# A change to a kernel

A Trainium2 kernel in raw Bass. Each change is traced through the code before it is run; then its result is given, and at the end why.

## The reference

~~~python
import numpy as np
import jax
import jax.numpy as jnp
def _softmax(x, axis=-1):
    return jax.nn.softmax(x, axis=axis)
def _gelu(x):
    return jax.nn.gelu(x, approximate=True)
def _silu(x):
    return jax.nn.silu(x)
def _sigmoid(x):
    return jax.nn.sigmoid(x)
def _layernorm(x, axis=-1, eps=1e-05):
    m = jnp.mean(x, axis=axis, keepdims=True)
    v = jnp.var(x, axis=axis, keepdims=True)
    return (x - m) / jnp.sqrt(v + eps)
def _scatter_add(tgt, idx, src, axis=0):
    return tgt.at[idx].add(src)
def _segment_sum(src, seg, n):
    return jax.ops.segment_sum(src, seg, n)
kernel_name = 'mk_rec_standalone_d1_rec_r8_6adf0b'
def setup_inputs(seed: int=0):
    np.random.seed(seed)
    _w = jnp.asarray
    def _rec_inputs():
        import jax
        import jax.numpy as jnp
        _rk = jax.random.key(seed)
        r_x = -0.000611745 + 1.00059 * jax.random.normal(jax.random.fold_in(_rk, 1), (512, 39, 64), jnp.float32)
        return r_x
    r_x = _rec_inputs()
    def _L0_rec_setup():
        import jax, jax.numpy as jnp
        import numpy as np
        B, M, D = (1024, 39, 64)
        H1, H2 = (128, 128)
        def _cin_forward(x, Ws):
            x0 = x
            h = x
            outs = []
            for W in Ws:
                h = jnp.einsum('bid,bjd,ijh->bhd', x0, h, W)
                outs.append(h)
            out = jnp.concatenate(outs, axis=1)
            return out.sum(axis=-1)
        key = jax.random.key(seed)
        kx, k0, k1 = jax.random.split(key, 3)
        x = jax.random.normal(kx, (B, M, D), dtype=jnp.float32)
        W0 = jax.random.uniform(k0, (M, M, H1), minval=-0.05, maxval=0.05, dtype=jnp.float32)
        W1 = jax.random.uniform(k1, (M, H1, H2), minval=-0.05, maxval=0.05, dtype=jnp.float32)
        return {'x': x, 'W0': W0, 'W1': W1}
    _L0_rec_all = _L0_rec_setup()
    _L0_rec_in = {k: v for k, v in _L0_rec_all.items() if k in ('W0', 'W1')}
    del _L0_rec_all
    return {'r_x': r_x, 'L0_rec_W0': _L0_rec_in['W0'], 'L0_rec_W1': _L0_rec_in['W1']}
def reference(r_x, L0_rec_W0, L0_rec_W1):
    import jax
    import jax.numpy as jnp
    def _L0_rec_ref(x, W0, W1):
        import jax, jax.numpy as jnp
        import numpy as np
        B, M, D = (1024, 39, 64)
        H1, H2 = (128, 128)
        def _cin_forward(x, Ws):
            x0 = x
            h = x
            outs = []
            for W in Ws:
                h = jnp.einsum('bid,bjd,ijh->bhd', x0, h, W)
                outs.append(h)
            out = jnp.concatenate(outs, axis=1)
            return out.sum(axis=-1)
        return _cin_forward(x, (W0, W1))
    y = _L0_rec_ref(r_x, L0_rec_W0, L0_rec_W1)
    return y
_drawn_inputs = setup_inputs
def setup_inputs(seed=0):
    import zlib
    import numpy as np
    out = dict(_drawn_inputs(seed))
    spreads = {}
    factors = {}
    for name, (base, spread) in spreads.items():
        noise = np.random.default_rng([zlib.crc32(name.encode()), seed]).standard_normal(out[name].shape)
        drawn = base * np.exp(spread * noise) if base else spread * noise
        out[name] = jnp.asarray(drawn.astype(out[name].dtype))
    for name, factor in factors.items():
        out[name] = (out[name] * factor).astype(out[name].dtype)
    return out
~~~

## The kernel

This version passes the check below.

~~~python
from contextlib import ExitStack
from itertools import product as every
import concourse.bass as bass
from concourse import mybir
F32 = mybir.dt.float32
ALU = mybir.AluOpType
FIELDS = 39
BLOCKS = {"P": (0, 7), "Q": (7, 7), "S": (14, 7), "p": (21, 6), "q": (27, 6), "s": (33, 6), "A": (0, 20), "B": (21, 18)}
LONE = 20
WINDOWS = ["PQB", "QBS", "BSP", "pqA", "qAs", "Asp"]
WIDE = 32
LISTED = 115
SINGLES = 10
PAIRED = LISTED - SINGLES
def block(name):
    first, n = BLOCKS[name]
    return list(range(first, first + n))
def window(w):
    return [f for name in WINDOWS[w] for f in block(name)]
ROW_W = [f for name in "pqAsp" + "PQBSP" for f in block(name)]
ROW_D = [f for name in "PQS" for f in block(name) + block(name)[:3]] + [f for name in "pqs" for f in block(name) + block(name)[:2]]
D_B = len(ROW_D)
ROW_D += block("B")
D_SINGLES = len(ROW_D)
ROW_D += block("p")[3:] + block("P") + block("Q") + block("p")[:3] + block("s")[3:] + block("S") + block("q") + block("s")[:4]
WINDOW_AT = [44, 51, 58, 0, 6, 12]
D_AT = {"P": 0, "Q": 10, "S": 20, "p": 30, "q": 38, "s": 46}
D_LONE = 26
TRIANGLES = [(0, 10, 0, "P"), (1, 10, 1, "Q"), (2, 10, 2, "S"), (0, 49, 3, "p"), (3, 10, 4, "q"), (3, 58, 5, "s")]
RECTANGLES = [
    (1, 38, 1, "P", 0, 7, "Q", 0, 7), (1, 87, 1, "Q", 0, 4, "S", 0, 7), (2, 87, 2, "Q", 4, 7, "S", 0, 7),
    (2, 38, 2, "S", 0, 7, "P", 0, 7), (0, 70, 3, "s", 0, 6, "p", 0, 6), (0, 106, 3, "p", 0, 3, "q", 0, 3),
    (3, 31, 4, "p", 3, 6, "q", 0, 6), (3, 49, 4, "p", 0, 3, "q", 3, 6), (3, 79, 5, "q", 0, 6, "s", 0, 6)]
LONE_LISTS = [(0, 38, 0, 0, 11), (2, 108, 2, 11, 18)]
PARTS = [[(0, 0, 49), (3, 49, 115)], [(1, 0, 115)], [(2, 0, 115)], [(4, 0, 58), (5, 58, 115)]]
def run_slot(n, m):
    if 2 * m <= n:
        return m * n
    return (n - m) * n + m
def w0_pairs():
    pairs = [(a, b) for a in block("P") + block("Q") + block("S") for b in block("B")]
    for x, y in ("PQ", "QS", "SP", "pq", "qs", "sp"):
        pairs += [(f, g) for f in block(x) for g in block(y)]
    for x in "PQSpqs":
        n = len(block(x))
        pairs += [(block(x)[j], block(x)[j + m]) for m in range(n) for j in range(n - m)]
    return pairs
W0_PAIRS = w0_pairs()
Y_WIDTH = len(W0_PAIRS)
Y_COLUMN = {frozenset(pair): c for c, pair in enumerate(W0_PAIRS)}
assert Y_WIDTH == FIELDS * (FIELDS + 1) // 2
def affine(at, counts):
    zero = (0,) * len(counts)
    start = at(*zero)
    steps = [at(*(zero[:k] + (1,) + zero[k + 1:])) - start if n > 1 else 0 for k, n in enumerate(counts)]
    for index in every(*(range(n) for n in counts)):
        assert at(*index) == start + sum(s * i for s, i in zip(steps, index))
    return start, list(zip(steps, counts))
def cin_kernel(nc: bass.Bass, x_w: bass.AP, x_d: bass.AP, w0: bass.AP, w1: bass.AP, c1: bass.AP, out: bass.AP):
    P, ALL_PAIRS, W_WORDS = x_w.shape
    D_WORDS = x_d.shape[2]
    HID = w1.shape[2]
    PAIRS = 64
    UNIT = 8
    FOUR = 4
    BATCHES = ALL_PAIRS // PAIRS
    UNITS = ALL_PAIRS // UNIT
    FOURS = ALL_PAIRS // FOUR
    B = 2 * PAIRS
    BANK = 512
    PROD = 4 * LISTED
    PRODS, WS, DS = 2, 2, 3
    WORDS = 56064
    assert B == P == HID == 128 and W_WORDS == len(ROW_W) and D_WORDS == len(ROW_D)
    ctx = ExitStack()
    with ctx:
        def sem(name):
            return ctx.enter_context(nc.semaphore(name))
        arena = ctx.enter_context(nc.sbuf_tensor("arena", [P, WORDS], F32))
        used = [0]
        def take(words):
            at = used[0]
            used[0] += words
            assert used[0] <= WORDS
            return at
        def view(start, *dims, rows=(0, P)):
            ap = [[WORDS, rows[1] - rows[0]]] + [[step, count] for step, count in dims]
            return bass.AP(arena, rows[0] * WORDS + start, ap)
        c0 = take(PAIRED * HID)
        s0 = [take(LISTED * B)]
        prod0 = take(PRODS * UNIT * PROD)
        w_0 = take(WS * UNIT * W_WORDS)
        d_0 = take(DS * UNIT * D_WORDS)
        out_sb0 = take(2 * HID)
        ident0 = take(HID)
        c1_0 = take(SINGLES * HID)
        s0.append(take(LISTED * B))
        y0 = c0
        w1_0 = y0 + FIELDS * Y_WIDTH
        assert prod0 <= w1_0 and w1_0 + FIELDS * HID <= w_0
        z0 = s0[1]
        w0_0, w0_second0 = d_0, w_0
        c1_second0 = d_0 + Y_WIDTH
        assert w0_second0 + Y_WIDTH <= d_0 and c1_second0 + SINGLES * HID <= out_sb0
        banks = [ctx.enter_context(nc.psum_tensor(f"stage{i}", [P, BANK], F32)) for i in range(6)]
        out_ps = [ctx.enter_context(nc.psum_tensor(f"out_ps{i}", [P, BANK], F32)) for i in range(2)]
        RING = len(banks)
        z_zeroed = sem("z_zeroed")
        ident_zeroed = sem("ident_zeroed")
        ident_ready = sem("ident_ready")
        w0_loaded = sem("w0_loaded")
        w0_ready = sem("w0_ready")
        w1_loaded = [sem(f"w1_loaded{i}") for i in range(3)]
        c1_loaded = sem("c1_loaded")
        c1_ready = sem("c1_ready")
        z_copied = sem("z_copied")
        z_begun = sem("z_begun")
        z_ready = sem("z_ready")
        filled = sem("filled")
        emptied = sem("emptied")
        w_loaded = [sem(f"w_loaded{i}") for i in range(WS)]
        d_loaded = [sem(f"d_loaded{i}") for i in range(DS)]
        prod_ready = sem("prod_ready")
        rest_ready = sem("rest_ready")
        singles_ready = sem("singles_ready")
        batch_done = sem("batch_done")
        out_copied = sem("out_copied")
        out_stored = sem("out_stored")
        W1_PIECES = [(0, 6), (6, 18), (18, FIELDS)]
        Y_PARTS = [(0, Y_WIDTH // 2), (Y_WIDTH // 2, Y_WIDTH)]
        Y_BANKS = FIELDS * len(Y_PARTS)
        Y_BANKS_OF = {x: (block(x)[-1] + 1) * len(Y_PARTS) for x in "PQSpqs"}
        TURNS = [(k, min(FOUR, PAIRED - k)) for k in range(0, PAIRED, FOUR)]
        SETUP_BANKS = Y_BANKS + len(TURNS)
        def filled_through_unit(u):
            return SETUP_BANKS + UNIT // FOUR * (u + 1)
        def emptied_through_four(q):
            return SETUP_BANKS + 2 * (q + 1)
        def y_at(f, a, b):
            return y0 + f * Y_WIDTH + Y_COLUMN[frozenset((a, b))]
        def z_at(column, w, slot, i):
            return z0 + (slot - SINGLES) * B + WIDE * column + window(w).index(i)
        def triangle_runs():
            for column, slot, w, x in TRIANGLES:
                fields = block(x)
                for m in range(len(fields)):
                    for part in WINDOWS[w]:
                        yield column, slot + run_slot(len(fields), m), w, x, fields, m, part
        NOT_MET = {("QS", 1, "Q"), ("QS", 2, "P"), ("SP", 2, "S"), ("sp", 3, "q"), ("pq", 3, "p"), ("pq", 4, "s")}
        block_ = ctx.enter_context(nc.Block())
        @block_.gpsimd
        def _(pool):
            nc.gpsimd.memset(view(z0, (1, PAIRED * B)), 0.0).then_inc(z_zeroed, 1)
            ident = view(ident0, (1, HID))
            nc.gpsimd.memset(ident, 0.0).then_inc(ident_zeroed, 1)
            pool.wait_ge(ident_zeroed, 1)
            nc.gpsimd.affine_select(out=ident, in_=ident, compare_op=ALU.not_equal, fill=1.0, base=0,
                                    pattern=[[-1, HID]], channel_multiplier=1).then_inc(ident_ready, 1)
            pool.wait_ge(z_zeroed, 1)
            def own_term(counts, z, y):
                to, to_axes = affine(z, counts)
                at, axes = affine(y, counts)
                return nc.gpsimd.tensor_copy(view(to, *to_axes), view(at, *axes))
            def within_block(letter):
                for column, slot, w, x, fields, m, part in triangle_runs():
                    if part == x == letter:
                        own_term((len(fields) - m, len(fields)),
                                 lambda j, c: z_at(column, w, slot + j, fields[c]),
                                 lambda j, c: y_at(fields[c], fields[j], fields[j + m]))
            def with_second_block(letter):
                for column, slot, w, x, x0, x1, y, g0, g1 in RECTANGLES:
                    if x != letter:
                        continue
                    f, g, n = block(x)[x0:x1], block(y), g1 - g0
                    for m in range(len(g) - g0):
                        done = own_term((x1 - x0, min(g1, len(g) - m) - g0),
                                        lambda a, b: z_at(column, w, slot + a * n + b, g[g0 + b + m]),
                                        lambda a, b: y_at(f[a], g[g0 + b], g[g0 + b + m]))
                return done
            def with_lone():
                for column, slot, w, b0, b1 in LONE_LISTS:
                    for x, y in ("pp", "pq", "ps", "qq", "qs", "ss"):
                        f = [b for b in block(x) if b0 <= b - 21 < b1]
                        if not f:
                            continue
                        at, i = slot + f[0] - 21 - b0, block(y)
                        if x != y:
                            own_term((len(f), len(i)), lambda j, c: z_at(column, w, at + j, i[c]),
                                     lambda j, c: y_at(LONE, f[j], i[c]))
                            continue
                        for m in range(i[-1] - f[0] + 1):
                            own_term((min(len(f), i[-1] - f[0] + 1 - m),), lambda j: z_at(column, w, at + j, f[j] + m),
                                     lambda j: y_at(LONE, f[j], f[j] + m))
            for letter in "PQSpqs":
                pool.wait_ge(emptied, Y_BANKS_OF[letter])
                within_block(letter)
                if letter == "S":
                    with_lone()
                with_second_block(letter).then_inc(z_copied, 1)
            for u in range(UNITS):
                pool.wait_ge(d_loaded[u % DS], 16 * (u // DS + 1))
                if u < PRODS:
                    pool.wait_ge(z_ready, 1)
                else:
                    pool.wait_ge(filled, filled_through_unit(u - PRODS))
                d, to = d_0 + u % DS * UNIT * D_WORDS, prod0 + u % PRODS * UNIT * PROD
                for column, slot, w, x in TRIANGLES:
                    n, x_at = len(block(x)), d + D_AT[x]
                    if n % 2 == 0:
                        nc.gpsimd.tensor_tensor(view(to + column * LISTED + slot + n * n // 2, (PROD, UNIT), (1, n // 2)),
                                                view(x_at, (D_WORDS, UNIT), (1, n // 2)),
                                                view(x_at + n // 2, (D_WORDS, UNIT), (1, n // 2)), ALU.mult)
                for column, slot, w, b0, b1 in LONE_LISTS:
                    done = nc.gpsimd.tensor_tensor(view(to + column * LISTED + slot, (PROD, UNIT), (1, b1 - b0)),
                                                   view(d + D_B + b0, (D_WORDS, UNIT), (1, b1 - b0)),
                                                   view(d + D_LONE, (D_WORDS, UNIT), (0, b1 - b0)), ALU.mult)
                done.then_inc(rest_ready, 1)
        @block_.sync
        def _(sp):
            sp.dma_start(view(w0_0, (1, Y_WIDTH)), w0[0]).then_inc(w0_loaded, 16)
            sp.dma_start(view(w0_second0, (1, Y_WIDTH)), w0[1]).then_inc(w0_loaded, 16)
            for i, (f0, f1) in enumerate(W1_PIECES):
                sp.dma_start(view(w1_0 + f0 * HID, (HID, f1 - f0), (1, HID)), w1[:, f0:f1, :])\
                    .then_inc(w1_loaded[i], 16)
            sp.dma_start(view(c1_0, (1, SINGLES * HID)), c1[0]).then_inc(c1_loaded, 16)
            sp.dma_start(view(c1_second0, (1, SINGLES * HID)), c1[1]).then_inc(c1_loaded, 16)
            def load_windows(u):
                if u >= WS:
                    sp.wait_ge(filled, filled_through_unit(u - WS))
                sp.dma_start(view(w_0 + u % WS * UNIT * W_WORDS, (W_WORDS, UNIT), (1, W_WORDS)),
                             x_w[:, u * UNIT:(u + 1) * UNIT, :]).then_inc(w_loaded[u % WS], 16)
            def load_listed(u):
                if u >= DS:
                    sp.wait_ge(prod_ready, u - DS + 1)
                    sp.wait_ge(rest_ready, u - DS + 1)
                    sp.wait_ge(singles_ready, u - DS + 1)
                sp.dma_start(view(d_0 + u % DS * UNIT * D_WORDS, (D_WORDS, UNIT), (1, D_WORDS)),
                             x_d[:, u * UNIT:(u + 1) * UNIT, :]).then_inc(d_loaded[u % DS], 16)
            sp.wait_ge(w0_ready, 1)
            for u in range(WS):
                load_windows(u)
            sp.wait_ge(filled, Y_BANKS)
            sp.wait_ge(c1_ready, 1)
            for u in range(DS):
                load_listed(u)
            for u in range(WS, UNITS):
                if u + 1 < UNITS and u + 1 >= DS:
                    load_listed(u + 1)
                load_windows(u)
        @block_.vector
        def _(dve):
            def add(counts, z, first, second):
                to, to_axes = affine(z, counts)
                a, a_axes = affine(first, counts)
                b, b_axes = affine(second, counts)
                return nc.vector.tensor_tensor(view(to, *to_axes), view(a, *a_axes), view(b, *b_axes), ALU.add)
            def rectangles():
                for column, slot, w, x, x0, x1, y, g0, g1 in RECTANGLES:
                    for part in WINDOWS[w]:
                        if part != y and (x + y, w, part) not in NOT_MET:
                            yield column, slot, w, x + y, block(x)[x0:x1], block(y)[g0:g1], part
            def mixed_of_rectangles(pairs):
                for column, slot, w, xy, f, g, part in rectangles():
                    if xy in pairs:
                        i = block(part)
                        add((len(f), len(g), len(i)), lambda a, b, c: z_at(column, w, slot + a * len(g) + b, i[c]),
                            lambda a, b, c: y_at(f[a], g[b], i[c]), lambda a, b, c: y_at(g[b], f[a], i[c]))
            def own_of_rectangles(pairs, letters):
                for column, slot, w, xy, f, g, part in rectangles():
                    for letter in "pqs" if part == "B" else part:
                        if xy in pairs and letter in letters:
                            i = block(letter)
                            def z(a, b, c):
                                return z_at(column, w, slot + a * len(g) + b, i[c])
                            add((len(f), len(g), len(i)), z, z, lambda a, b, c: y_at(i[c], f[a], g[b]))
            def mixed_of_triangles(x0, part0):
                for column, slot, w, x, fields, m, part in triangle_runs():
                    if x == x0 and part == part0 and m:
                        i = block(part)
                        done = add((len(fields) - m, len(i)), lambda j, c: z_at(column, w, slot + j, i[c]),
                                   lambda j, c: y_at(fields[j], fields[j + m], i[c]),
                                   lambda j, c: y_at(fields[j + m], fields[j], i[c]))
                return done
            def own_of_triangles(x0, part0):
                for column, slot, w, x, fields, m, part in triangle_runs():
                    if x == x0 and part == part0:
                        i = block(part)
                        def z(j, c):
                            return z_at(column, w, slot + j, i[c])
                        add((len(fields) - m, len(i)), z,
                            z if m else lambda j, c: y_at(fields[j], fields[j], i[c]),
                            lambda j, c: y_at(i[c], fields[j], fields[j + m]))
            def own_of_sevens(letter):
                i = block(letter)
                for m in range(7):
                    slot = SINGLES + run_slot(7, m)
                    def z(x, j, c):
                        return z_at(x, x, slot + j, i[c])
                    add((3, 7 - m, len(i)), z, z if m else lambda x, j, c: y_at(7 * x + j, 7 * x + j, i[c]),
                        lambda x, j, c: y_at(i[c], 7 * x + j, 7 * x + j + m))
            def own_of_second_block(xy):
                for column, slot, w, x, x0, x1, y, g0, g1 in RECTANGLES:
                    if x + y == xy:
                        f, g, i, n = block(x)[x0:x1], block(y)[g0:g1], block(y), g1 - g0
                        def z(a, b, c):
                            return z_at(column, w, slot + a * n + b, i[c])
                        done = add((x1 - x0, n, len(i)), z, z, lambda a, b, c: y_at(i[c], f[a], g[b]))
                return done
            def own_of_lone(letter):
                i = block(letter)
                for column, slot, w, b0, b1 in LONE_LISTS:
                    def z(b, c):
                        return z_at(column, w, slot + b, i[c])
                    add((b1 - b0, len(i)), z, z, lambda b, c: y_at(i[c], 21 + b0 + b, LONE))
            def products(u):
                dve.wait_ge(d_loaded[u % DS], 16 * (u // DS + 1))
                if u >= PRODS:
                    dve.wait_ge(filled, filled_through_unit(u - PRODS))
                d, to = d_0 + u % DS * UNIT * D_WORDS, prod0 + u % PRODS * UNIT * PROD
                D, T = (D_WORDS, UNIT), (PROD, UNIT)
                mult = nc.vector.tensor_tensor
                for column, slot, w, x in TRIANGLES:
                    n, at, x_at = len(block(x)), to + column * LISTED + slot, d + D_AT[x]
                    whole = (n + 1) // 2
                    mult(view(at, T, (n, whole), (1, n)), view(x_at, D, (0, whole), (1, n)),
                         view(x_at, D, (1, whole), (1, n)), ALU.mult)
                for column, slot, w, x, x0, x1, y, g0, g1 in RECTANGLES:
                    done = mult(view(to + column * LISTED + slot, T, (g1 - g0, x1 - x0), (1, g1 - g0)),
                                view(d + D_AT[x] + x0, D, (1, x1 - x0), (0, g1 - g0)),
                                view(d + D_AT[y] + g0, D, (0, x1 - x0), (1, g1 - g0)), ALU.mult)
                done.then_inc(prod_ready, 1)
            dve.wait_ge(w0_loaded, 32)
            w0_all = view(w0_0, (1, Y_WIDTH))
            nc.vector.tensor_tensor(w0_all, w0_all, view(w0_second0, (1, Y_WIDTH)), ALU.add).then_inc(w0_ready, 1)
            dve.wait_ge(c1_loaded, 32)
            c1_all = view(c1_0, (1, SINGLES * HID))
            nc.vector.tensor_tensor(c1_all, c1_all, view(c1_second0, (1, SINGLES * HID)), ALU.add).then_inc(c1_ready, 1)
            dve.wait_ge(z_zeroed, 1)
            SEVENS = ("PQ", "QS", "SP")
            dve.wait_ge(emptied, Y_BANKS_OF["P"])
            mixed_of_triangles("P", "B")
            mixed_of_triangles("P", "Q").then_inc(z_begun, 1)
            dve.wait_ge(emptied, Y_BANKS_OF["Q"])
            mixed_of_rectangles(("PQ",))
            mixed_of_triangles("Q", "B")
            mixed_of_triangles("Q", "S").then_inc(z_begun, 1)
            dve.wait_ge(z_begun, 1)
            own_of_triangles("P", "Q")
            dve.wait_ge(z_copied, 1)
            own_of_second_block("PQ")
            dve.wait_ge(emptied, Y_BANKS_OF["S"])
            mixed_of_rectangles(("QS", "SP"))
            mixed_of_triangles("S", "B")
            mixed_of_triangles("S", "P").then_inc(z_begun, 1)
            dve.wait_ge(z_begun, 3)
            own_of_rectangles(("PQ",), "S")
            own_of_triangles("Q", "S")
            own_of_triangles("S", "P")
            dve.wait_ge(z_copied, 2)
            own_of_second_block("QS")
            dve.wait_ge(emptied, Y_BANKS_OF["p"])
            own_of_rectangles(SEVENS, "p")
            own_of_sevens("p")
            mixed_of_triangles("p", "q")
            mixed_of_triangles("p", "A").then_inc(z_begun, 1)
            dve.wait_ge(z_begun, 4)
            own_of_triangles("p", "A")
            dve.wait_ge(z_copied, 3)
            own_of_second_block("SP")
            own_of_lone("p")
            dve.wait_ge(emptied, Y_BANKS_OF["q"])
            own_of_rectangles(SEVENS, "q")
            own_of_sevens("q")
            own_of_triangles("p", "q")
            mixed_of_rectangles(("pq",))
            mixed_of_triangles("q", "s")
            mixed_of_triangles("q", "A").then_inc(z_begun, 1)
            dve.wait_ge(z_begun, 5)
            own_of_rectangles(("pq",), "A")
            own_of_triangles("q", "A")
            own_of_lone("q")
            dve.wait_ge(z_copied, 4)
            own_of_second_block("pq")
            dve.wait_ge(emptied, Y_BANKS_OF["s"])
            own_of_rectangles(SEVENS, "s")
            own_of_sevens("s")
            own_of_triangles("q", "s")
            own_of_lone("s")
            mixed_of_rectangles(("qs", "sp"))
            mixed_of_triangles("s", "p")
            mixed_of_triangles("s", "A").then_inc(z_begun, 1)
            dve.wait_ge(z_begun, 6)
            own_of_rectangles(("qs", "sp"), "Ap")
            own_of_triangles("s", "A")
            own_of_triangles("s", "p")
            dve.wait_ge(z_copied, 5)
            own_of_second_block("qs")
            dve.wait_ge(z_copied, 6)
            own_of_second_block("sp").then_inc(z_ready, 1)
            dve.wait_ge(z_ready, 1)
            for u in range(UNITS):
                products(u)
        @block_.scalar
        def _(act):
            g = 0
            for f in range(FIELDS):
                for a, b in Y_PARTS:
                    act.wait_ge(filled, g + 1)
                    nc.scalar.copy(view(y0 + f * Y_WIDTH + a, (1, b - a)), banks[g % RING][:, 0:b - a]).then_inc(emptied, 1)
                    g += 1
            for k, n in TURNS:
                act.wait_ge(filled, g + 1)
                nc.scalar.copy(view(c0 + k * HID, (1, n * HID)), banks[g % RING][:, 0:n * HID]).then_inc(emptied, 1)
                g += 1
            def take_out(n):
                act.wait_ge(batch_done, n + 1)
                if n >= 1:
                    act.wait_ge(out_stored, 16 * n)
                nc.scalar.copy(view(out_sb0, (1, 2 * HID)), out_ps[n % 2][:, 0:2 * HID]).then_inc(out_copied, 1)
                act.wait_ge(out_copied, n + 1)
                act.dma_start(out[n * B:(n + 1) * B, :], view(out_sb0, (1, 2 * HID))).then_inc(out_stored, 16)
            def singles(u):
                act.wait_ge(d_loaded[u % DS], 16 * (u // DS + 1))
                nc.scalar.copy(view(prod0 + u % PRODS * UNIT * PROD, (PROD, UNIT), (LISTED, 4), (1, SINGLES)),
                               view(d_0 + u % DS * UNIT * D_WORDS + D_SINGLES, (D_WORDS, UNIT), (SINGLES, 4), (1, SINGLES)))\
                    .then_inc(singles_ready, 1)
            act.wait_ge(z_ready, 1)
            for u in range(PRODS):
                singles(u)
            for q in range(FOURS):
                n, t = divmod(q * FOUR, PAIRS)
                act.wait_ge(filled, SETUP_BANKS + q + 1)
                for s in range(2):
                    nc.scalar.copy(view(s0[n % 2] + s * PAIRS + t, (B, LISTED), (1, FOUR)),
                                   banks[2 * (q % 2) + s][:, 0:LISTED * FOUR].rearrange("p (n b) -> p n b", b=FOUR))\
                        .then_inc(emptied, 1)
                u = (q + 1) * FOUR // UNIT - 1
                if (q + 1) * FOUR % UNIT == 0 and u + PRODS < UNITS:
                    singles(u + PRODS)
                if t == PAIRS - FOUR and n >= 1:
                    take_out(n - 1)
            take_out(BATCHES - 1)
            act.wait_ge(out_stored, 16 * BATCHES)
        @block_.tensor
        def _(pe):
            def claim(g):
                if g >= RING:
                    pe.wait_ge(emptied, g - RING + 1)
                return banks[g % RING]
            g = 0
            pe.wait_ge(w0_ready, 1)
            for f in range(FIELDS):
                for i, (f0, _) in enumerate(W1_PIECES):
                    if f == f0:
                        pe.wait_ge(w1_loaded[i], 16)
                for a, b in Y_PARTS:
                    nc.tensor.matmul(claim(g)[:, 0:b - a], view(w1_0 + f * HID, (1, HID)), view(w0_0 + a, (1, b - a)),
                                     start=True, stop=True).then_inc(filled, 1)
                    g += 1
            pe.wait_ge(ident_ready, 1)
            pe.wait_ge(z_ready, 1)
            for k, n in TURNS:
                bank = claim(g)
                for m in range(n):
                    done = nc.tensor.transpose(bank[:, m * HID:(m + 1) * HID], view(z0 + (k + m) * B, (1, B)),
                                               view(ident0, (1, HID)))
                done.then_inc(filled, 1)
                g += 1
            ORDER = [(0, 0), (3, 0), (0, 1), (3, 1), (1, 0), (2, 0)]
            def sum_four(unit_place, half, four_place):
                for r in range(FOUR):
                    t = half * FOUR + r
                    for column, part in ORDER:
                        w, a, b = PARTS[column][part]
                        for s in range(2):
                            rows = (s * P // 2, (s + 1) * P // 2)
                            done = nc.tensor.matmul(
                                banks[2 * four_place + s][WIDE * column:WIDE * (column + 1), 0:LISTED * FOUR]
                                .rearrange("p (n b) -> p b n", b=FOUR)[:, r, a:b],
                                view(w_0 + (unit_place * UNIT + t) * W_WORDS + WINDOW_AT[w], (1, WIDE), rows=rows),
                                view(prod0 + (unit_place * UNIT + t) * PROD + column * LISTED + a, (1, b - a), rows=rows),
                                start=True, stop=True)
                done.then_inc(filled, 1)
            def weigh(n, k):
                if k == 0:
                    pe.wait_ge(emptied, emptied_through_four((n + 1) * PAIRS // FOUR - 1))
                    if n == 0:
                        pe.wait_ge(c1_ready, 1)
                    if n >= 2:
                        pe.wait_ge(out_copied, n - 1)
                if k < SINGLES:
                    weights, to = view(c1_0 + k * HID, (1, HID)), out_ps[n % 2][:, 0:HID]
                else:
                    weights, to = view(c0 + (k - SINGLES) * HID, (1, HID)), out_ps[n % 2][:, HID:2 * HID]
                done = nc.tensor.matmul(to, view(s0[n % 2] + k * B, (1, B)), weights, start=k == 0, stop=k == LISTED - 1,
                                        skip_group_check=True)
                if k == LISTED - 1:
                    done.then_inc(batch_done, 1)
            IN_BATCH = PAIRS // UNIT
            pe.wait_ge(emptied, SETUP_BANKS)
            with pe.register("w_wanted") as w_wanted, pe.register("unit_wanted") as unit_wanted, \
                    pe.register("banks_wanted") as banks_wanted:
                pe.reg_mov(w_wanted, 16)
                pe.reg_mov(unit_wanted, 1)
                pe.reg_mov(banks_wanted, emptied_through_four(-2))
                with pe.Fori(0, IN_BATCH // PRODS):
                    for v in range(PRODS):
                        pe.wait_ge(w_loaded[v], w_wanted)
                        pe.wait_ge(prod_ready, unit_wanted)
                        pe.wait_ge(rest_ready, unit_wanted)
                        pe.wait_ge(singles_ready, unit_wanted)
                        pe.reg_add(unit_wanted, unit_wanted, 1)
                        for half in range(2):
                            pe.wait_ge(emptied, banks_wanted)
                            pe.reg_add(banks_wanted, banks_wanted, 2)
                            sum_four(v, half, half)
                    pe.reg_add(w_wanted, w_wanted, 16)
            for u in range(IN_BATCH, UNITS):
                pe.wait_ge(w_loaded[u % WS], 16 * (u // WS + 1))
                pe.wait_ge(prod_ready, u + 1)
                pe.wait_ge(rest_ready, u + 1)
                pe.wait_ge(singles_ready, u + 1)
                for half in range(2):
                    pe.wait_ge(emptied, emptied_through_four(2 * u + half - 2))
                    sum_four(u % PRODS, half, half)
                n, v = divmod(u, IN_BATCH)
                for k in range(v * LISTED // IN_BATCH, (v + 1) * LISTED // IN_BATCH):
                    weigh(n - 1, k)
            for k in range(LISTED):
                weigh(BATCHES - 1, k)
def kernel(r_x, L0_rec_W0, L0_rec_W1):
    import numpy as _np
    import concourse.bacc as _bacc
    from concourse import mybir as _mybir
    from concourse.bass_utils import run_bass_kernel_spmd as _run
    x, w0, w1 = (_np.asarray(a) for a in (r_x, L0_rec_W0, L0_rec_W1))
    batch, fields, dim = x.shape
    hid = w0.shape[2]
    f32 = _np.float32
    by_row = x.reshape(batch // 128, 2, 64, fields, dim).transpose(1, 4, 0, 2, 3).reshape(2 * dim, batch // 2, fields)
    lists = _np.zeros((2, hid, Y_WIDTH), f32)
    for c, (f, g) in enumerate(W0_PAIRS):
        lists[0, :, c] = w0[f, g]
        if f != g:
            lists[1, :, c] = w0[g, f]
    c1, met = _np.zeros((2, 128, SINGLES, hid), f32), set()
    for column in range(4):
        w = PARTS[column][0][0]
        for slot in range(SINGLES):
            f = ROW_D[D_SINGLES + column * SINGLES + slot]
            for row, i in enumerate(window(w)):
                if frozenset((f, i)) not in met:
                    met.add(frozenset((f, i)))
                    c1[0, WIDE * column + row, slot] = w0[f, i]
                    if f != i:
                        c1[1, WIDE * column + row, slot] = w0[i, f]
    assert len(met) == fields * (fields + 1) // 2
    laid_out = (("x_w", by_row[:, :, ROW_W]), ("x_d", by_row[:, :, ROW_D]), ("w0", lists),
                ("w1", w1.transpose(1, 0, 2)), ("c1", c1.reshape(2, 128, -1)))
    nc = _bacc.Bacc("TRN2", target_bir_lowering=False, num_devices=1, dynamic_dma_scratch_size=4096)
    arrays, args = {}, []
    for name, a in laid_out:
        a = _np.ascontiguousarray(a)
        arrays[f"in_{name}"] = a
        args.append(nc.dram_tensor(f"in_{name}", a.shape, _mybir.dt.from_np(a.dtype), kind="ExternalInput").ap())
    out_shape = (batch, w0.shape[2] + w1.shape[2])
    args.append(nc.dram_tensor("out", out_shape, _mybir.dt.float32, kind="ExternalOutput").ap())
    cin_kernel(nc, *args)
    r = _run(nc, [arrays], core_ids=[0])
    return r.results[0]["out"]
~~~

## The check

Each version is built for the chip and then run in the instruction-level simulator with its race detector on. The run must end, and the outputs must be finite and agree with the reference within bounds. A version can fail by a data race, a semaphore race, a deadlock, NaN or inf, wrong values, a read of memory that it has not written, or a refusal by the build. The simulator fills memory that was never written with NaN and refuses most reads of bytes that still belong to an earlier tile.

## Change 1, to the kernel above

~~~diff
--- before.py
+++ after.py
@@ -69,8 +69,13 @@
     B = 2 * PAIRS
     BANK = 512
     PROD = 4 * LISTED
-    PRODS, WS, DS = 2, 2, 3
-    WORDS = 56064
+    PRODS, WS, DS = 2, 2, 2
+    IN_BATCH = PAIRS // UNIT
+    EACH = PAIRED // IN_BATCH
+    HALVES = [(0, EACH // 2), (EACH // 2, EACH)]
+    REST = LISTED - IN_BATCH * EACH
+    REST_HALVES = [(0, EACH // 2), (EACH // 2, REST)]
+    WORDS = 56832
     assert B == P == HID == 128 and W_WORDS == len(ROW_W) and D_WORDS == len(ROW_D)
     ctx = ExitStack()
     with ctx:
@@ -91,6 +96,7 @@
         prod0 = take(PRODS * UNIT * PROD)
         w_0 = take(WS * UNIT * W_WORDS)
         d_0 = take(DS * UNIT * D_WORDS)
+        t_0 = take(EACH * B)
         out_sb0 = take(2 * HID)
         ident0 = take(HID)
         c1_0 = take(SINGLES * HID)
@@ -101,9 +107,9 @@
         z0 = s0[1]
         w0_0, w0_second0 = d_0, w_0
         c1_second0 = d_0 + Y_WIDTH
-        assert w0_second0 + Y_WIDTH <= d_0 and c1_second0 + SINGLES * HID <= out_sb0
+        assert REST <= EACH and w0_second0 + Y_WIDTH <= d_0 and c1_second0 + SINGLES * HID <= out_sb0
         banks = [ctx.enter_context(nc.psum_tensor(f"stage{i}", [P, BANK], F32)) for i in range(6)]
-        out_ps = [ctx.enter_context(nc.psum_tensor(f"out_ps{i}", [P, BANK], F32)) for i in range(2)]
+        out_ps = ctx.enter_context(nc.psum_tensor("out_ps", [P, BANK], F32))
         RING = len(banks)
         z_zeroed = sem("z_zeroed")
         ident_zeroed = sem("ident_zeroed")
@@ -123,8 +129,9 @@
         prod_ready = sem("prod_ready")
         rest_ready = sem("rest_ready")
         singles_ready = sem("singles_ready")
-        batch_done = sem("batch_done")
-        out_copied = sem("out_copied")
+        staged = sem("staged")
+        weighed = sem("weighed")
+        out_free = sem("out_free")
         out_stored = sem("out_stored")
         W1_PIECES = [(0, 6), (6, 18), (18, FIELDS)]
         Y_PARTS = [(0, Y_WIDTH // 2), (Y_WIDTH // 2, Y_WIDTH)]
@@ -197,7 +204,7 @@
                 if letter == "S":
                     with_lone()
                 with_second_block(letter).then_inc(z_copied, 1)
-            for u in range(UNITS):
+            def small_products(u):
                 pool.wait_ge(d_loaded[u % DS], 16 * (u // DS + 1))
                 if u < PRODS:
                     pool.wait_ge(z_ready, 1)
@@ -215,6 +222,40 @@
                                                    view(d + D_B + b0, (D_WORDS, UNIT), (1, b1 - b0)),
                                                    view(d + D_LONE, (D_WORDS, UNIT), (0, b1 - b0)), ALU.mult)
                 done.then_inc(rest_ready, 1)
+            def stage(first, a, b, half):
+                if half >= 2:
+                    pool.wait_ge(weighed, half - 1)
+                nc.gpsimd.tensor_copy(view(t_0 + a * B, (1, (b - a) * B)), view(first + a * B, (1, (b - a) * B)))\
+                    .then_inc(staged, 1)
+            for u in range(PRODS):
+                small_products(u)
+            half = 0
+            for u in range(UNITS):
+                if u + PRODS < UNITS:
+                    small_products(u + PRODS)
+                if u == 0:
+                    nc.gpsimd.memset(ident, 0.0).then_inc(out_free, 1)
+                n, v = divmod(u, IN_BATCH)
+                if n == 0:
+                    continue
+                s_at = s0[(n - 1) % 2]
+                if v == 0:
+                    pool.wait_ge(emptied, emptied_through_four(n * PAIRS // FOUR - 1))
+                for a, b in HALVES:
+                    stage(s_at + (SINGLES + v * EACH) * B, a, b, half)
+                    half += 1
+                if v == IN_BATCH - 1:
+                    for a, b in REST_HALVES:
+                        if b < REST:
+                            stage(s_at, a, b, half)
+                        else:
+                            pool.wait_ge(weighed, half - 1)
+                            nc.gpsimd.tensor_copy(view(t_0 + a * B, (1, (SINGLES - a) * B)),
+                                                  view(s_at + a * B, (1, (SINGLES - a) * B)))
+                            nc.gpsimd.tensor_copy(view(t_0 + SINGLES * B, (1, (REST - SINGLES) * B)),
+                                                  view(s_at + (SINGLES + IN_BATCH * EACH) * B, (1, (REST - SINGLES) * B)))\
+                                .then_inc(staged, 1)
+                        half += 1
         @block_.sync
         def _(sp):
             sp.dma_start(view(w0_0, (1, Y_WIDTH)), w0[0]).then_inc(w0_loaded, 16)
@@ -413,11 +454,12 @@
                 nc.scalar.copy(view(c0 + k * HID, (1, n * HID)), banks[g % RING][:, 0:n * HID]).then_inc(emptied, 1)
                 g += 1
             def take_out(n):
-                act.wait_ge(batch_done, n + 1)
+                halves = IN_BATCH * len(HALVES) + len(REST_HALVES)
+                act.wait_ge(weighed, halves * (n + 1) if n < BATCHES - 1 else halves * n + 1)
                 if n >= 1:
                     act.wait_ge(out_stored, 16 * n)
-                nc.scalar.copy(view(out_sb0, (1, 2 * HID)), out_ps[n % 2][:, 0:2 * HID]).then_inc(out_copied, 1)
-                act.wait_ge(out_copied, n + 1)
+                nc.scalar.copy(view(out_sb0, (1, 2 * HID)), out_ps[:, 0:2 * HID]).then_inc(out_free, 1)
+                act.wait_ge(out_free, n + 2)
                 act.dma_start(out[n * B:(n + 1) * B, :], view(out_sb0, (1, 2 * HID))).then_inc(out_stored, 16)
             def singles(u):
                 act.wait_ge(d_loaded[u % DS], 16 * (u // DS + 1))
@@ -481,53 +523,72 @@
                                 view(prod0 + (unit_place * UNIT + t) * PROD + column * LISTED + a, (1, b - a), rows=rows),
                                 start=True, stop=True)
                 done.then_inc(filled, 1)
-            def weigh(n, k):
-                if k == 0:
-                    pe.wait_ge(emptied, emptied_through_four((n + 1) * PAIRS // FOUR - 1))
-                    if n == 0:
-                        pe.wait_ge(c1_ready, 1)
-                    if n >= 2:
-                        pe.wait_ge(out_copied, n - 1)
-                if k < SINGLES:
-                    weights, to = view(c1_0 + k * HID, (1, HID)), out_ps[n % 2][:, 0:HID]
-                else:
-                    weights, to = view(c0 + (k - SINGLES) * HID, (1, HID)), out_ps[n % 2][:, HID:2 * HID]
-                done = nc.tensor.matmul(to, view(s0[n % 2] + k * B, (1, B)), weights, start=k == 0, stop=k == LISTED - 1,
-                                        skip_group_check=True)
-                if k == LISTED - 1:
-                    done.then_inc(batch_done, 1)
-            IN_BATCH = PAIRS // UNIT
+            def begin_out():
+                nothing = view(ident0, (1, HID))
+                nc.tensor.matmul(out_ps[:, 0:2 * HID], nothing, view(ident0, (0, 2), (1, HID)), start=True, stop=False,
+                                 skip_group_check=True)
+            def weigh(s_at, c_at, single, stop=False):
+                return nc.tensor.matmul(out_ps[:, 0:HID] if single else out_ps[:, HID:2 * HID], view(s_at, (1, B)),
+                                        view(c_at, (1, HID)), start=False, stop=stop, skip_group_check=True)
+            def weigh_staged(v, a, b):
+                for k in range(a, b):
+                    done = weigh(t_0 + k * B, c0 + k * HID + v * (EACH * HID), False)
+                done.then_inc(weighed, 1)
+            def weigh_rest(s_at, last_at, a, b):
+                for k in range(a, b):
+                    if k < SINGLES:
+                        done = weigh(s_at + k * B, c1_0 + k * HID, True)
+                    else:
+                        done = weigh(last_at, c0 + (PAIRED - 1) * HID, False, stop=True)
+                return done
+            def turn(w_wanted, unit_wanted, banks_wanted, behind):
+                for v in range(PRODS):
+                    pe.wait_ge(w_loaded[v], w_wanted)
+                    pe.wait_ge(prod_ready, unit_wanted)
+                    pe.wait_ge(rest_ready, unit_wanted)
+                    pe.wait_ge(singles_ready, unit_wanted)
+                    pe.reg_add(unit_wanted, unit_wanted, 1)
+                    for half in range(2):
+                        pe.wait_ge(emptied, banks_wanted)
+                        pe.reg_add(banks_wanted, banks_wanted, 2)
+                        sum_four(v, half, half)
+                    behind(v)
+                pe.reg_add(w_wanted, w_wanted, 16)
             pe.wait_ge(emptied, SETUP_BANKS)
             with pe.register("w_wanted") as w_wanted, pe.register("unit_wanted") as unit_wanted, \
-                    pe.register("banks_wanted") as banks_wanted:
+                    pe.register("banks_wanted") as banks_wanted, pe.register("staged_wanted") as staged_wanted, \
+                    pe.register("out_wanted") as out_wanted:
                 pe.reg_mov(w_wanted, 16)
                 pe.reg_mov(unit_wanted, 1)
                 pe.reg_mov(banks_wanted, emptied_through_four(-2))
+                pe.reg_mov(staged_wanted, 1)
+                pe.reg_mov(out_wanted, 1)
                 with pe.Fori(0, IN_BATCH // PRODS):
-                    for v in range(PRODS):
-                        pe.wait_ge(w_loaded[v], w_wanted)
-                        pe.wait_ge(prod_ready, unit_wanted)
-                        pe.wait_ge(rest_ready, unit_wanted)
-                        pe.wait_ge(singles_ready, unit_wanted)
-                        pe.reg_add(unit_wanted, unit_wanted, 1)
-                        for half in range(2):
-                            pe.wait_ge(emptied, banks_wanted)
-                            pe.reg_add(banks_wanted, banks_wanted, 2)
-                            sum_four(v, half, half)
-                    pe.reg_add(w_wanted, w_wanted, 16)
-            for u in range(IN_BATCH, UNITS):
-                pe.wait_ge(w_loaded[u % WS], 16 * (u // WS + 1))
-                pe.wait_ge(prod_ready, u + 1)
-                pe.wait_ge(rest_ready, u + 1)
-                pe.wait_ge(singles_ready, u + 1)
-                for half in range(2):
-                    pe.wait_ge(emptied, emptied_through_four(2 * u + half - 2))
-                    sum_four(u % PRODS, half, half)
-                n, v = divmod(u, IN_BATCH)
-                for k in range(v * LISTED // IN_BATCH, (v + 1) * LISTED // IN_BATCH):
-                    weigh(n - 1, k)
-            for k in range(LISTED):
-                weigh(BATCHES - 1, k)
+                    turn(w_wanted, unit_wanted, banks_wanted, lambda v: None)
+                pe.wait_ge(c1_ready, 1)
+                def staged_half():
+                    pe.wait_ge(staged, staged_wanted)
+                    pe.reg_add(staged_wanted, staged_wanted, 1)
+                with pe.Fori(1, BATCHES):
+                    pe.wait_ge(out_free, out_wanted)
+                    pe.reg_add(out_wanted, out_wanted, 1)
+                    begin_out()
+                    with pe.Fori(0, IN_BATCH, PRODS) as first:
+                        def weigh_unit(v):
+                            for a, b in HALVES:
+                                staged_half()
+                                weigh_staged(first + v, a, b)
+                        turn(w_wanted, unit_wanted, banks_wanted, weigh_unit)
+                    for a, b in REST_HALVES:
+                        staged_half()
+                        weigh_rest(t_0, t_0 + SINGLES * B, a, b).then_inc(weighed, 1)
+            s_at = s0[(BATCHES - 1) % 2]
+            pe.wait_ge(out_free, BATCHES)
+            begin_out()
+            pe.wait_ge(emptied, emptied_through_four(FOURS - 1))
+            for k in range(IN_BATCH * EACH):
+                weigh(s_at + (SINGLES + k) * B, c0 + k * HID, False)
+            weigh_rest(s_at, s_at + (LISTED - 1) * B, 0, REST).then_inc(weighed, 1)
 def kernel(r_x, L0_rec_W0, L0_rec_W1):
     import numpy as _np
     import concourse.bacc as _bacc
@@ -557,7 +618,7 @@
     assert len(met) == fields * (fields + 1) // 2
     laid_out = (("x_w", by_row[:, :, ROW_W]), ("x_d", by_row[:, :, ROW_D]), ("w0", lists),
                 ("w1", w1.transpose(1, 0, 2)), ("c1", c1.reshape(2, 128, -1)))
-    nc = _bacc.Bacc("TRN2", target_bir_lowering=False, num_devices=1, dynamic_dma_scratch_size=4096)
+    nc = _bacc.Bacc("TRN2", target_bir_lowering=False, num_devices=1, dynamic_dma_scratch_size=1024)
     arrays, args = {}, []
     for name, a in laid_out:
         a = _np.ascontiguousarray(a)
~~~

### Trace

1. The hunks in order.
 - Constants: `DS` 3 to 2; adds `IN_BATCH`, `EACH`, `HALVES`, `REST`, `REST_HALVES`; `WORDS` becomes 56832.
 - Arena: adds `t_0` (EACH*B words) between `d_0` and `out_sb0`. The assert gains `REST <= EACH`.
 - PSUM: the two-tile `out_ps` becomes one tensor.
 - Semaphores: `batch_done` and `out_copied` go; `staged`, `weighed` and `out_free` arrive.
 - gpsimd: the unit loop becomes `small_products(u)`; `stage` copies S slices into `t_0`; `ident` is re-zeroed.
 - scalar: `take_out` waits on `weighed` and increments `out_free`.
 - tensor: weighing now runs from `t_0` inside nested `Fori` loops, after a zero matmul `begin_out`.
 - Host: `dynamic_dma_scratch_size` 4096 to 1024.
 No hunk touches `load_windows`, `load_listed` or their loops: the hunk headers move from 222 to 413 with the same offset of +41 on both sides.

2. Sizes. ALL_PAIRS = 256, so BATCHES = 4, UNITS = 32, FOURS = 64, IN_BATCH = 8. EACH = 105 // 8 = 13, HALVES = (0,6),(6,13), REST = 115 - 104 = 11, REST_HALVES = (0,6),(6,11). W_WORDS = 44 + 46 = 90; D_WORDS = 72 + 40 = 112. Does the arena fit? The takes are 13440 + 14720 + 7360 + 1440 + 1792 + 1664 + 256 + 128 + 1280 + 14720 = 56800, at most 56832. In bytes 56832*4 = 227328, plus 1024 of scratch is 228352, under 229376 (224 KiB). The old total was 224256 + 4096 = 228352, the same. No DMA is issued from gpsimd in the printed code, so the smaller scratch is not exercised.

3. Asserts on aliases. w1_0 + 39*128 = 30420 + 4992 = 35412, at most w_0 = 35520. w0_second0 + 780 = 36300, at most d_0 = 36960. c1_second0 + 1280 = d_0 + 2060, at most out_sb0 = d_0 + 3456. The second c1 list now extends into `t_0` (from d_0 + 1792). Could gpsimd overwrite it early? `stage` runs after waits on `d_loaded`, and sync starts those loads after `sp.wait_ge(c1_ready, 1)`, so the vector read has finished. That closes.

4. PSUM: six stage banks and one `out_ps` bank make seven of eight. `begin_out` writes 256 columns, within one bank, and its single start covers both halves; later matmuls use start=False. The Trainium skill's rule that a start clears the whole bank's written bits on the quadrants fits this, with 128 partitions written.

5. Now the effect of `DS = 2` on the unchanged sync queue. The first loop is `for u in range(DS): load_listed(u)`, which now issues units 0 and 1 only. The second is `for u in range(WS, UNITS):` with `if u + 1 < UNITS and u + 1 >= DS: load_listed(u + 1)`. Its first trip is u = 2, so it calls `load_listed(3)`. Question: does anything call `load_listed(2)`? With the old DS = 3 the prologue issued 0, 1, 2 and the loop began at 3. With DS = 2 the prologue stops at 1 and the loop still begins at 3. The guard `u + 1 >= DS` can only skip calls, not add one. Unit 2 is never loaded.

6. Follow the first trips.
 - Prologue: d_loaded[0] reaches 16 (unit 0), d_loaded[1] reaches 16 (unit 1).
 - Loop u = 2: `load_listed(3)` waits prod_ready, rest_ready and singles_ready at 3 - 2 + 1 = 2. Vector's `products(0)` and `products(1)` need d_loaded at 16 and no `filled` wait; gpsimd runs `small_products(0)` and `(1)`; scalar runs `singles(0)` and `(1)`. All three reach 2. Unit 3 goes to slot 1, and d_loaded[1] becomes 32. `load_windows(2)` then waits filled through unit 0, which the tensor engine gives, and w_loaded[0] becomes 32.
 - Loop u = 3: `load_listed(4)` waits prod_ready at 4 - 2 + 1 = 3.

7. Who can make prod_ready 3? Only `products(2)`, which begins with `dve.wait_ge(d_loaded[u % DS], 16 * (u // DS + 1))`: d_loaded[0] at 32. The value is 16; its next increment would come from `load_listed(4)`, which stands behind the prod_ready wait on the same sync queue. gpsimd waits for the same 32 in `small_products(2)`, its first call after the two-unit prologue. Scalar waits for it in `singles(2)`. The tensor engine finishes units 0 and 1, then waits for prod_ready at 3. All five queues are stopped: sync on prod_ready, vector, gpsimd and scalar on d_loaded[0], tensor on prod_ready.

8. Could a race or wrong read be reported before that? Through unit 1 the waits are as follows. Reload of slot 1 by unit 3 comes after all three readers of unit 1 reported. The wait at 16 on d_loaded[1] had been passed by all its waiters before the increment to 32, because each reports afterwards through prod_ready, rest_ready or singles_ready. Stage banks are reused under `emptied` waits with `banks_wanted` starting at SETUP_BANKS - 2, then rising by 2 per four, the same sequence as before. The re-zeroing of `ident`, all `t_0` copies, `out_free` and `weighed` lie after `small_products(2)` and are never reached.

9. Later places, briefly. The first `weigh_staged` would offset c0 by a `Fori` index expression, `first + v`, times EACH*HID; whether the builder takes that address on a matmul operand is not shown by the printed lines. The staged counts (18 halves per batch: 16 plus 2) agree with `take_out`'s `halves * (n + 1)`. `stage` waits `weighed` at half - 1 before rewriting the half two back, which is consistent in count for the early batches.

10. Weighing. Space, alias and bank sums close. The missing load of unit 2 is certain on every schedule and leaves every queue blocked early in the first batch, before the new staging code runs. The only rival is a build refusal of the dynamic weight address, for which no printed line gives evidence. The forecast is a deadlock: d_loaded[0] stuck at 16 against waits for 32, prod_ready stuck at 2 against waits for 3.

Verdict before the run: it deadlocks (chance of passing: 2 in 100).

### Result

The version deadlocked.

~~~text
DeadlockException: Deadlock detected!
simulate(): machine quiescent with 17 timeline(s) still parked — deadlock:
  core 0 I-1691: parked on SemWait { wait: SyncWait { sync_type: semaphore, id: 117, ant_name: Some("d_loaded0"), wait_mode: sem_ge_imm, wait_value: Some(32), wait_reg: None }, receive_overhead_ns: 8 }
  core 0 I-197: parked on SemWait { wait: SyncWait { sync_type: semaphore, id: 117, ant_name: Some("d_loaded0"), wait_mode: sem_ge_imm, wait_value: Some(32), wait_reg: None }, receive_overhead_ns: 8 }
  core 0 I-2260: parked on SemWait { wait: SyncWait { sync_type: semaphore, id: 119, ant_name: Some("prod_ready"), wait_mode: sem_ge_reg, wait_value: None, wait_reg: Some("PE_unit_wanted") }, receive_overhead_ns: 12 }
[cut]
~~~

## Trying a fix

Steps 5 to 7 found this fault. The two parked waits on `d_loaded0` for 32 are readers of unit 2, and the `prod_ready` wait through `PE_unit_wanted` is the tensor engine's wait. The remaining timelines are cut. The repair must issue `load_listed(2)` before `load_listed(4)`.

~~~diff
--- before.py
+++ after.py
@@ -283,5 +283,5 @@
             sp.wait_ge(filled, Y_BANKS)
             sp.wait_ge(c1_ready, 1)
-            for u in range(DS):
+            for u in range(WS + 1):
                 load_listed(u)
             for u in range(WS, UNITS):
~~~

The prologue now issues units 0, 1 and 2, and the loop starts at 3, so each unit is loaded once. Unit 2 waits for all three ready counts at 1, which need only unit 0 and come before any window reload. The staging code now runs for the first time. Its counts of 18 halves per batch and the final 55 agree on a recount. The main risk is the loop-indexed address in `weigh_staged`, or a hazard in the new copies. Chance of passing: 82 in 100.

The patched version passed the check.

The run confirms that unit 2 was the only missing load and that the counts close through the last batch; the version was not run on a chip. The patch cures the fault and keeps `DS` at 2 and the lead of `u + 1`, giving up nothing. The guard `u + 1 >= DS` is true on every trip, as it was with `DS` at 3. With `DS` at 4 it would skip unit 3, so it is another place to mend.

## Why change 1 failed

The deciding rule comes from the code: a wait needs an increment that can still be issued. The next increment of `d_loaded[0]` stood on the sync queue behind a wait that needed it. In the original kernel `DS` = 3 made the prologue end exactly where `u + 1` began. A chip would hang too (not run), since the semaphore counts are the same there.

The trace in hindsight. The forecast was right. Step 5 decided it by asking which call loads unit 2, and steps 6 and 7 carried it to the counts; these steps hold. The message shows the waits for 32 and the tensor wait on `prod_ready`; the 16, the 2 and the 3 come from the code. Recounted: 56800 words taken of the 56832 in the arena, 228352 bytes for the whole arena with the scratch, 18 halves per batch.

Step 9 left open whether the builder takes the `first + v` weight offset. The simulator started on this version, and the patched version keeps that line and passes, so the build accepts it; its behaviour on a chip is not run.

To carry over. When a buffer depth changes and a prefetch loop starts at a fixed lead such as `u + 1`, list the units that the prologue and the loop load together and check that each unit appears exactly once.
